# A change to a kernel

A Trainium2 kernel in raw Bass. Each change is traced through the code before it is run; then its result is given, and at the end why.

## The inputs

From the reference program:

~~~python
kernel_name = 'mk_macaron_d1_jaxref_r4_8cde1e'
~~~

The reference program's inputs, by name, type and shape:

~~~text
L0_attn_x: float32 [2, 2048, 256]
L0_attn_in_proj_w: float32 [1024, 256]
L0_attn_conv_w: float32 [512, 4]
L0_attn_conv_b: float32 [512]
L0_attn_x_proj_w: float32 [96, 512]
L0_attn_dt_proj_w: float32 [512, 64]
L0_attn_dt_proj_b: float32 [512]
L0_attn_A_log: float32 [512, 16]
L0_attn_D: float32 [512]
L0_attn_out_proj_w: float32 [256, 512]
L0_attn_c_fc_w: float32 [512, 256]
L0_attn_c_proj_w: float32 [256, 512]
L0_ffn_gate_w: float32 [8, 256]
L0_ffn_gate_b: float32 [8]
L0_ffn_W1: float32 [8, 256, 1024]
L0_ffn_b1: float32 [8, 1024]
L0_ffn_W2: float32 [8, 1024, 256]
L0_ffn_b2: float32 [8, 256]
~~~

## The kernel

This version passes the check below. Parts that the changes do not touch are left out, as marked.

~~~python
import concourse.bass as bass
from concourse import mybir
from contextlib import ExitStack
FP32 = mybir.dt.float32
FP32R = mybir.dt.float32r
BF16 = mybir.dt.bfloat16
U32 = mybir.dt.uint32
ALU = mybir.AluOpType
ACT = mybir.ActivationFunctionType
AX = mybir.AxisListType
P = 128
TOKENS, D = 4096, 256
BATCH = 2
TT = TOKENS // P
DK = D // P
EXPERTS, FF, TOPK = 8, 1024, 2
CAP = 640
ROWS_E = TOPK * CAP
BLOCKS = EXPERTS * ROWS_E // P
CH = 256
CPE = ROWS_E // CH
CHT = CH // P
NCHUNK = EXPERTS * CPE
FK = FF // P
FP = FK // 2
DROPPED = 20000
LN_EPS = 1e-5
RMS_EPS = 1.1920928955078125e-07
DI, DS, DC, DR = 512, 16, 4, 64
EK = DI // P
CT = 512
CTT = CT // P
MCH = TOKENS // CT
XPR = DR + 2 * DS
W_IN, W_XP = 0, DK * 2 * DI
W_DT = W_XP + EK * XPR
W_OUT = W_DT + DI
W_FC = W_OUT + EK * D
W_PJ = W_FC + DK * 2 * D
W_ALL = W_PJ + EK * D
C_CW, C_CB, C_DB, C_D, C_AL, C_ALL = 0, 4, 5, 6, 7, 7 + DS
def sem_maker(nc, C, tag):
    def get(name, own=False):
        full = f"{tag}_{name}" if own else f"{tag[0]}_{name}"
        if full not in C["sems"]:
            C["sems"][full] = C["whole"].enter_context(nc.semaphore(full))
        return C["sems"][full]
    return get
def buf_maker(nc, ctx, tag):
    return lambda name, shape, dt=FP32: ctx.enter_context(nc.sbuf_tensor(f"{tag}_{name}", shape, dt))
def chain(eng, sem, before=0):
    count = [0]
    def link(instruction):
        count[0] += 1
        instruction.then_inc(sem, 1)
        eng.wait_ge(sem, before + count[0])
    return link
def route(nc, tag, X, C, PS, R, raw, W1, W2, xrows, yrows, x_dram, zero_rows):
    ctx = ExitStack()
    with ctx:
        sem, sb = sem_maker(nc, C, tag), buf_maker(nc, ctx, tag)
# ... lines 62 to 64 left out
        NX = 4
# ... lines 66 to 79 left out
        kept = sb("kept", [P, TOPK, EXPERTS])
# ... lines 81 to 93 left out
        GT, NH = 4, 4
# ... lines 95 to 111 left out
        QUARTERS, HALVES = 4, 2
        Q = TT // QUARTERS
# ... lines 114 to 119 left out
            def store(h):
                for g in range(NX):
                    sp.wait_ge(xn_ok, h * NX + (g + 1))
                    sp.dma_start(xrows[bass.ds(h * (NX * 4 * P) + g * 4 * P, 4 * P), :].rearrange("(t p) d -> p t d", p=P),
                                 xn[:, g, :, :]).then_inc(xn_out[g], 16)
# ... lines 125 to 146 left out
        def _(dve):
            V = nc.vector
# ... lines 149 to 158 left out
            def normed(out, t):
                return V.tensor_scalar(out, X[:, bass.ds(t, 1), :].rearrange("p o d -> p (o d)"),
                                       mean[:, bass.ds(t, 1)], rstd[:, bass.ds(t, 1)], ALU.subtract, ALU.mult)
            def statistics(q):
# ... lines 163 to 166 left out
                LINKS = 6
# ... lines 168 to 179 left out
            def norm(h, quarter):
                dve.wait_ge(rstd_ok, h * 2 + (quarter + 1))
                for g in (2 * quarter, 2 * quarter + 1):
                    dve.wait_ge(xn_free, h * NX + (g + 1))
                    dve.wait_ge(tp_ok, h * NX + (g + 1))
                    for a in range(4):
                        last = normed(xn[:, g, a, :], h * (2 * Q) + (g * 4 + a))
                    last.then_inc(xn_ok, 1)
# ... lines 188 to 228 left out
            for c in range(TOPK):
                link(V.tensor_tensor(w1[:, :, :], pos[:, c, :, :],
                                     base[:, c, :].unsqueeze(1).to_broadcast([P, TT, EXPERTS]), ALU.add))
                link(V.tensor_tensor(w1[:, :, :], w1[:, :, :], oh[:, c, :, :], ALU.mult))
                link(V.tensor_reduce(slot[:, c, :], w1[:, :, :], AX.X, ALU.add))
# ... lines 234 to 237 left out
            flat = lambda a: a[:, :, :].rearrange("p c t -> p (c t)")
            link(V.tensor_tensor(flat(low_u), flat(slot_u), masks[:, 0, :].bitcast(U32), ALU.bitwise_and))
            link(V.tensor_copy(low[:, :, :], low_u[:, :, :]))
            link(V.tensor_tensor(high[:, :, :], slot[:, :, :], low[:, :, :], ALU.subtract))
# ... lines 242 to 244 left out
            with dve.Fori(0, TT // (NH * GT), 1) as i:
                for g in range(NH):
                    dve.wait_ge(hot_used, i * NH + (g + 1))
                    for a in range(GT):
                        for c in range(TOPK):
                            t = bass.ds(i * (NH * GT) + (g * GT + a), 1)
                            last = V.tensor_scalar(inlow[:, g, a, c, :], count_b[:, :], low[:, c, t], None, ALU.is_equal)
                    dve.wait_ge(abs_ok, i * (2 * NH) + (2 * g + 2))
                    for c in range(TOPK):
                        no = tile_no[:, c, bass.ds(i * (NH * GT) + g * GT, GT)]
                        last = V.tensor_tensor(inblock[:, g, c, :, 0, :], hot[:, g, c, :, :],
                                               no.unsqueeze(2).to_broadcast([P, GT, BLOCKS]), ALU.mult)
                    last.then_inc(hot_ok, 1)
            dve.wait_ge(tab_ok, 1)
# ... lines 259 to 262 left out
            link(V.tensor_copy(R["dest"][:, :], tab[:, 1, :]))
            both = masks[:, 1, 0:1].bitcast(U32).to_broadcast([P, BLOCKS])
            V.tensor_tensor(R["token"][:, :], R["dest"][:, :], both, ALU.bitwise_and)
        @block.gpsimd
        def _(gp):
            G = nc.gpsimd
# ... lines 269 to 276 left out
            with gp.Fori(0, QUARTERS, 1) as q:
                gp.wait_ge(var_ok, q + 1)
                rs = rstd[:, bass.ds(q * Q, Q)]
                G.tensor_tensor(rs, rs, mhalf[:, 0:Q], ALU.pow).then_inc(rstd_ok, 1)
            gp.wait_ge(place_ok, 1)
            with gp.Fori(0, TT // (NH * GT), 1) as i:
                for g in range(NH):
                    gp.wait_ge(hot_used, i * NH + (g + 1))
                    for c in range(TOPK):
                        t = bass.ds(i * (NH * GT) + g * GT, GT)
                        last = G.tensor_tensor(hot[:, g, c, :, :], count[:, 0:BLOCKS].unsqueeze(1).to_broadcast([P, GT, BLOCKS]),
                                               high[:, c, t].unsqueeze(2).to_broadcast([P, GT, BLOCKS]), ALU.subtract)
                    last.then_inc(apart_ok, 1)
        @block.scalar
        def _(act):
            with act.Fori(0, HALVES, 1) as h:
                for pair in range(0, NX, 2):
                    for g in range(2):
                        act.wait_ge(tp_ok, h * NX + (pair + g + 1 + TP0))
                        nc.scalar.activation(xnT[:, g, :, :], PS[:, 2 * g:2 * g + 2, :], ACT.Copy).then_inc(xnT_ok, 1)
                    for g in range(2):
                        act.wait_ge(lgp_ok, h * NX + (pair + g + 1))
                        nc.scalar.activation(lg[:, bass.ds(h * (NX * 4) + (pair + g) * 4, 4), :],
                                             PS[:, 4 + g, 0:4 * EXPERTS].rearrange("p (t e) -> p t e", e=EXPERTS),
                                             ACT.Copy).then_inc(lg_ok, 1)
            act.wait_ge(sh_ok, 1)
            nc.scalar.activation(lg[:, :, :], lg[:, :, :], ACT.Exp).then_inc(ex_ok, 1)
            with act.Fori(0, TT // (NH * GT), 1) as i:
                for g in range(NH):
# ... lines 306 to 308 left out
                    act.wait_ge(abs_ok, i * (2 * NH) + (2 * g + 1))
                    nc.scalar.activation(one, one, ACT.Relu, scale=-1.0, bias=1.0).then_inc(abs_ok, 1)
                    act.wait_ge(abs_ok, i * (2 * NH) + (2 * g + 2))
                    nc.scalar.activation(inblock[:, g, :, :, 1, :].rearrange("p c a s -> p (c a) s"), one, ACT.Copy,
                                         scale=part_no[:, :]).then_inc(block_ok, 1)
        @block.tensor
        def _(pe):
# ... lines 316 to 353 left out
def load_quarter(sp, W1, W2, raw, e, q):
    if q < 2:
        return sp.dma_start(raw[:, q, :], W1[bass.ds(e, 1), q * P:(q + 1) * P, :].rearrange("o p f -> p (o f)"))
    src = W2[bass.ds(e, 1), (q - 2) * 4 * P:(q - 1) * 4 * P, :].rearrange("o (j p) d -> p (o j) d", p=P)
    return sp.dma_start(raw[:, q, :].rearrange("p (j d) -> p j d", d=D), src)
def experts(nc, tag, C, PS, R, raw, xrows, yrows, W1, W2, b2):
    ctx = ExitStack()
    with ctx:
        sem, sb = sem_maker(nc, C, tag), buf_maker(nc, ctx, tag)
# ... lines 363 to 370 left out
        ysb = sb("ysb", [P, 2, CHT, D])
        gix = sb("gix", [P, 2, CHT], U32)
        six = sb("six", [P, 2, CHT], U32)
        b2_all = sb("b2", [P, EXPERTS, D])
        b2_in = sem("b2_in")
# ... lines 376 to 385 left out
        TURN = 2 * CPE
        Y0, YB0, YF0 = 1, 2, 2
        def chunks(eng, step):
            with eng.Fori(0, EXPERTS // 2 - 1, 1) as i:
                for c in range(TURN):
                    step(i, c, False)
            for c in range(TURN):
                step(EXPERTS // 2 - 1, c, True)
        def rows_of(eng, i, e2):
            return eng.value_load(R["rows"][0:1, bass.ds(i * 2 + e2, 1)], min_val=0, max_val=ROWS_E)
        def if_taken(eng, rows, c, work, signal):
            j = c % CPE
            if j < 2:
                return work()
            eng.sem_inc(passed, 1)
            with eng.If(rows > j * CH):
                work()
            with eng.Else():
                for s, so_far, n in signal:
                    eng.wait_ge(s, so_far)
                    eng.sem_inc(s, n)
        @block.sync
        def _(sp):
            def load_w(e, q):
                load_quarter(sp, W1, W2, raw, e, q).then_inc(wraw[q], 16)
            sp.dma_start(b2_all[:, :, :].rearrange("p e d -> p (e d)"), b2.to_broadcast([P, EXPERTS * D])).then_inc(b2_in, 16)
            def step(i, c, last):
                e2, j = divmod(c, CPE)
                if j < 4 and not (last and e2 == 1):
                    sp.wait_ge(wl_ok, i * 8 + (4 * e2 + j + 1))
                    load_w(i * 2 + (e2 + 1), j)
            chunks(sp, step)
        @block.gpsimd
        def _(gp):
            G = nc.gpsimd
            last_token, last_dest = gp.to_reg(TOKENS - 1), gp.to_reg(TOPK * TOKENS - 1)
            def indices(i, c, buffer, table, done):
                G.tensor_copy(buffer[:, c % 2, :], R[table][:, bass.ds(i * (TURN * CHT) + c * CHT, CHT)]).then_inc(done, 1)
                gp.wait_ge(done, i * TURN + (c + 1))
                gp.sem_inc(carried, 1)
            def gather(i, c):
                indices(i, c, gix, "token", gx_ok)
                for t in range(CHT):
                    G.indirect_dma_start(out=xin[:, c % 2, t, :], out_offset=None, in_=xrows,
                                         in_offset=bass.IndirectOffsetOnAxis(ap=gix[:, c % 2, t:t + 1], axis=0),
                                         bounds_check=last_token, oob_is_err=False).then_inc(xin_ok[c % 2], 16)
            def scatter(i, c):
                indices(i, c, six, "dest", sx_ok)
                for t in range(CHT):
                    G.indirect_dma_start(out=yrows, out_offset=bass.IndirectOffsetOnAxis(ap=six[:, c % 2, t:t + 1], axis=0),
                                         in_=ysb[:, c % 2, t, :], in_offset=None, bounds_check=last_dest,
                                         oob_is_err=False).then_inc(stored[c % 2], 16)
            def step(i, c, first=False, last=False):
                if not (last and c + 3 >= TURN):
                    gp.wait_ge(xT_ok, i * TURN + (c + 2))
                    gather(i, c + 3)
                if not first:
                    gp.wait_ge(stored[(c - 1) % 2], i * (16 * CHT * CPE) + 16 * CHT * ((c - 1) // 2 + 1))
                    gp.sem_inc(ysb_free, 1)
                gp.wait_ge(yb_ok, i * TURN + (c + 1 + YB0))
                scatter(i, c)
# ... lines 447 to 458 left out
        def _(pe):
            M = nc.tensor.matmul
            pe.sem_inc(y_ok, Y0)
            def turn(i, c, first=False):
                pe.wait_ge(xin_ok[c % 2], i * (16 * CHT * CPE) + 16 * CHT * (c // 2 + 1))
                if not first:
                    pe.wait_ge(xl_ok, i * TURN + c)
                for k in range(DK):
                    for t in range(CHT):
                        last = nc.tensor.transpose(PS[:, B_XT, k * CH + t * P:k * CH + (t + 1) * P],
                                                   xin[:, c % 2, t, k * P:(k + 1) * P], C["ident"][:, :])
                last.then_inc(xT_ok, 1)
            rows = [None]
            def up(i, c, first=False):
                e2, j = divmod(c, CPE)
                w = e2 % 2
                if j == 0:
                    pe.wait_ge(wl_ok, i * 8 + (4 * e2 + 2))
                pe.wait_ge(xl_ok, i * TURN + (c + 1))
                if_taken(pe, rows[0], c, lambda: up_products(i, c, w, first), [(s1_ok, i * (TURN * FP) + c * FP, FP)])
            def up_products(i, c, w, first):
                for pair in range(FP):
                    if not first:
                        pe.wait_ge(u_ok, i * (TURN * FP) + ((c - 1) * FP + pair + 1))
                    for m in range(2):
                        f = slice((2 * pair + m) * P, (2 * pair + m + 1) * P)
                        terms = [(wx[:, w, k, f], rx[:, c % 2, k, :]) for k in range(DK)
                                 for wx, rx in ((wh, xh), (wh, xl), (wl, xh))]
                        for n, (a, r) in enumerate(terms):
                            last = M(PS[:, B_S1 + pair, m * CH:(m + 1) * CH], a, r, start=(n == 0), stop=(n == len(terms) - 1))
                    last.then_inc(s1_ok, 1)
            def down(i, c):
                e2, j = divmod(c, CPE)
                w = e2 % 2
                if j == 0:
                    pe.wait_ge(wl_ok, i * 8 + (4 * e2 + 4))
                pe.wait_ge(hl_ok, i * (TURN * FP) + (c + 1) * FP)
                pe.wait_ge(yb_ok, i * TURN + (c - 1 + YB0))
                if_taken(pe, rows[0], c, lambda: down_products(c, w), [(y_ok, i * TURN + (c + Y0), 1)])
            def down_products(c, w):
                for t in range(CHT):
                    ts = slice(t * P, (t + 1) * P)
                    terms = [(hx[:, c % 2, f, ts], wx[:, w, 2 + f // 4, (f % 4) * D:(f % 4 + 1) * D])
                             for f in range(FK) for hx, wx in ((hh, wh), (hl, wh), (hh, wl))]
                    for n, (a, r) in enumerate(terms):
                        last = M(PS[:, B_Y + c % 2, t * D:(t + 1) * D], a, r, start=(n == 0), stop=(n == len(terms) - 1))
                last.then_inc(y_ok, 1)
# ... lines 506 to 508 left out
            def step(i, c, last):
                if c % CPE == 0:
                    rows[0] = rows_of(pe, i, c // CPE)
                if not (last and c + 2 >= TURN):
                    turn(*((i, c + 2) if c + 2 < TURN else (i + 1, c + 2 - TURN)))
                if not (last and c + 1 >= TURN):
                    up(*((i, c + 1) if c + 1 < TURN else (i + 1, c + 1 - TURN)))
                down(i, c)
            chunks(pe, step)
        @block.scalar
        def _(act):
            A = nc.scalar.activation
            def split_w(e2, i, q):
                act.wait_ge(wraw[q], i * 32 + 16 * (e2 + 1))
                A(wh[:, e2 % 2, q, :], raw[:, q, :], ACT.Copy).then_inc(wh_ok, 1)
            def rows(i, c):
                act.wait_ge(xT_ok, i * TURN + (c + 1))
                A(xh[:, c % 2, :, :].rearrange("p k c -> p (k c)"), PS[:, B_XT, :], ACT.Copy).then_inc(xh_ok, 1)
            taken = [None]
            def hidden(i, c):
                if_taken(act, taken[0], c, lambda: high(i, c), [(hh_ok, i * (TURN * FP) + c * FP, FP)])
            def high(i, c):
                for pair in range(FP):
                    act.wait_ge(u_ok, i * (TURN * FP) + (c * FP + pair + 1))
                    A(hh[:, c % 2, 2 * pair:2 * pair + 2, :], u[:, pair, :, :], ACT.Relu).then_inc(hh_ok, 1)
# ... lines 534 to 538 left out
            def step(i, c, last):
                e2, j = divmod(c, CPE)
                if j == 0:
                    taken[0] = rows_of(act, i, e2)
                if not (last and c + 2 >= TURN):
                    act.wait_ge(s1_ok, i * (TURN * FP) + (c + 1) * FP)
                    rows(*((i, c + 2) if c + 2 < TURN else (i + 1, c + 2 - TURN)))
                act.wait_ge(y_ok, i * TURN + (c + Y0))
                if not (last and c + 1 >= TURN):
                    hidden(*((i, c + 1) if c + 1 < TURN else (i + 1, c + 1 - TURN)))
                if j >= 1 and not (last and e2 == 1):
                    split_w(*((1, i) if e2 == 0 else (0, i + 1)), j - 1)
            chunks(act, step)
        @block.vector
        def _(dve):
            V = nc.vector
            dve.sem_inc(yb_ok, YB0)
            dve.sem_inc(ysb_free, YF0)
            def split_w(e2, i, q):
                dve.wait_ge(wh_ok, i * 8 + (4 * e2 + q + 1))
                V.tensor_tensor(wl[:, e2 % 2, q, :], raw[:, q, :], wh[:, e2 % 2, q, :].bitcast(FP32), ALU.subtract).then_inc(wl_ok, 1)
            def rows(i, c):
                dve.wait_ge(xh_ok, i * TURN + (c + 1))
                V.tensor_tensor(xl[:, c % 2, :, :].rearrange("p k c -> p (k c)"), PS[:, B_XT, :],
                                xh[:, c % 2, :, :].rearrange("p k c -> p (k c)").bitcast(FP32), ALU.subtract).then_inc(xl_ok, 1)
            taken = [None]
            def hidden(i, c):
                if_taken(dve, taken[0], c, lambda: bias_and_low(i, c),
                         [(u_ok, i * (TURN * FP) + c * FP, FP), (hl_ok, i * (TURN * FP) + c * FP, FP)])
            def bias_and_low(i, c):
                e2 = c // CPE
                def bias(pair):
                    dve.wait_ge(s1_ok, i * (TURN * FP) + (c * FP + pair + 1))
                    b1 = C["b1"][:, bass.ds(i * (2 * FK) + (e2 * FK + 2 * pair), 2)]
                    V.tensor_tensor(u[:, pair, :, :], PS[:, B_S1 + pair, :].rearrange("p (m c) -> p m c", m=2),
                                    b1.unsqueeze(2).to_broadcast([P, 2, CH]), ALU.add).then_inc(u_ok, 1)
                def low(pair):
                    dve.wait_ge(hh_ok, i * (TURN * FP) + (c * FP + pair + 1))
                    V.scalar_tensor_tensor(hl[:, c % 2, 2 * pair:2 * pair + 2, :], u[:, pair, :, :], 0.0,
                                           hh[:, c % 2, 2 * pair:2 * pair + 2, :].bitcast(FP32), ALU.max, ALU.subtract).then_inc(hl_ok, 1)
# ... lines 579 to 583 left out
            def out(i, c):
                e2 = c // CPE
                dve.wait_ge(y_ok, i * TURN + (c + 1 + Y0))
                dve.wait_ge(ysb_free, i * TURN + (c - 1 + YF0))
                b2 = b2_all[:, bass.ds(i * 2 + e2, 1), :].rearrange("p o d -> p (o d)")
                V.tensor_tensor(ysb[:, c % 2, :, :], PS[:, B_Y + c % 2, :].rearrange("p (t d) -> p t d", t=CHT),
                                b2.unsqueeze(1).to_broadcast([P, CHT, D]), ALU.add).then_inc(yb_ok, 1)
            for q in range(4):
                split_w(0, 0, q)
# ... lines 593 to 610 left out
def combine(nc, tag, C, X, R, yrows, out_dram):
    ctx = ExitStack()
    with ctx:
        sem, sb = sem_maker(nc, C, tag), buf_maker(nc, ctx, tag)
        NB, GT = 4, 4
# ... lines 616 to 619 left out
        GROUPS = TT // GT
        @block.sync
        def _(sp):
            with sp.Fori(0, GROUPS // NB, 1) as i:
                for b in range(NB):
                    sp.wait_ge(added, i * NB + (b + 1))
                    for c in range(TOPK):
                        src = yrows[bass.ds(i * (NB * GT * P) + (b * GT * P + c * TOKENS), GT * P), :]
                        sp.dma_start(got[:, b, c, :, :], src.rearrange("(t p) d -> p t d", p=P)).then_inc(landed[b], 16)
        @block.vector
        def _(dve):
            V = nc.vector
            dve.sem_inc(added, NB)
            with dve.Fori(0, GROUPS // NB, 1) as i:
                for b in range(NB):
                    dve.wait_ge(landed[b], i * (16 * TOPK) + 16 * TOPK)
                    for c in range(TOPK):
                        if c > 0:
                            dve.wait_ge(done, i * NB + (b + 1))
                        for a in range(GT):
                            t = bass.ds(i * (NB * GT) + (b * GT + a), 1)
                            x = X[:, t, :].rearrange("p o d -> p (o d)")
                            last = V.scalar_tensor_tensor(x, got[:, b, c, a, :], R["w"][:, c, t], x, ALU.mult, ALU.add)
                        last.then_inc(done if c == 0 else added, 1)
        @block.scalar
        def _(act):
            for q in range(GROUPS):
                act.wait_ge(added, NB + (q + 1))
                act.dma_start(out_dram[q * GT * P:(q + 1) * GT * P, :].rearrange("(t p) d -> p t d", p=P),
                              X[:, q * GT:(q + 1) * GT, :]).then_inc(stored, 16)
            act.wait_ge(stored, 16 * GROUPS)
def mamba(nc, X, C, PS, R, yrows, mamba_w, mamba_c, bc_dram):
    ctx = ExitStack()
    with ctx:
        sem, sb = sem_maker(nc, C, "m"), buf_maker(nc, ctx, "m")
        MW = sb("MW", [P, W_ALL])
        mc = sb("mc", [P, EK, C_ALL])
        A = sb("A", [P, EK, DS])
        skip = sb("skip", [P, EK, P])
        taps = sb("taps", [P, EK, DC, P])
        mask = sb("mask", [P, MCH + 1], U32)
        fmask = sb("fmask", [P, MCH])
        st = sb("st", [P, 2 * CTT, 6])
        tk = sb("tk", [P, 5, TT])
        nmean, rstd, rrms, shift, rshift = (tk[:, n, :] for n in range(5))
        var = sb("var", [P, 2, 2 * CTT])
        mhalf = sb("mhalf", [P, 2, 2 * CTT])
        XI = sb("XI", [P, EK, DC - 1 + CT])
        U = sb("U", [P, 2, EK, CT])
        T3 = sb("T3", [P, EK, CT])
        HID = sb("HID", [P, EK, CT])
        xrT = sb("xrT", [P, DK, CT])
        hT = sb("hT", [P, DK, CT])
        XR = sb("XR", [P, CTT, D])
        XP = sb("XP", [P, CTT, D])
        ssq = sb("ssq", [P, CTT])
        SZ = sb("SZ", [P, 2, EK, CT])
        DT = sb("DT", [P, EK, CT])
        DTU = sb("DTU", [P, EK, CT])
        dB = sb("dB", [P, 2, 2, CT])
        G = sb("G", [P, 2, 2, CT])
        ST = sb("ST", [P, DS, EK])
        NBC = 4
        BC = sb("BC", [P, NBC, 2, CT])
        sp1 = sb("sp1", [P, 2, CT])
        XD = sb("XD", [P, CT])
        w_in, mc_in, dch, a_raw, a_ok, diag_ok = (sem(n) for n in ("w_in", "mc_in", "dch", "a_raw", "a_ok", "diag_ok"))
        var_ok, pow_ok, stat_ok, w_in2 = (sem(n) for n in ("var_ok", "pow_ok", "stat_ok", "w_in2"))
        landed, joined, join_ch, stat_ch = [sem(f"landed{b}") for b in range(2)], sem("joined"), sem("join_ch"), sem("stat_ch")
        f_w, f_r = sem("f_w"), sem("f_r")
        k_w, k_r = sem("k_w"), sem("k_r")
        xr_ok, tail_ok, u_ok, sz_ok = sem("xr_ok"), sem("tail_ok"), sem("u_ok"), sem("sz_ok")
        sp_exp, sp_ln, dt_ok, dtu_ok = (sem(n) for n in ("sp_exp", "sp_ln", "dt_ok", "dtu_ok"))
        bc_out = sem("bc_out")
        b_in, c_in = ([sem(f"{n}_in{b}") for b in range(NBC)] for n in "bc")
        dA_ok, dB_ok, scanned, g_ok, g_read, kept = (sem(n) for n in ("dA_ok", "dB_ok", "scanned", "g_ok", "g_read", "kept"))
        yz_ok, xn_ok, sq_ok, v_ok, rs_ok, hr_ok, q_ok, xa_ok = (sem(n) for n in (
            "yz_ok", "xn_ok", "sq_ok", "v_ok", "rs_ok", "hr_ok", "q_ok", "xa_ok"))
        block = ctx.enter_context(nc.Block())
        B_F, B_K, B_DA, B_H, B_Y = 0, 1, 2, 4, 6
        PAIRS = EK // 2
        STEPS = PAIRS * DS
        F_USE = {use: n for n, use in enumerate(
            [("T", 0), ("T", 1), ("x", 0), ("x", 1), ("c", 0), ("x", 2), ("x", 3), ("c", 1), ("z", 0), ("c", 2), ("c", 3),
             ("z", 1), ("z", 2), ("z", 3), ("xp", 0), ("dt", 0), ("dt", 1), ("dt", 2), ("dt", 3)])}
        K_USE = {use: n for n, use in enumerate(
            [("out", 0), ("out", 1), ("T", 0), ("T", 1), ("fc", 0), ("fc", 1), ("fc", 2), ("fc", 3), ("pj", 0), ("pj", 1)])}
        NF, NK = len(F_USE), len(K_USE)
        KR0, XA0 = 1, 1
        ON_PE, ON_ACT, ON_DVE, ON_POOL = range(4)
        _ = None
        EARLY = {
            ("xr", 0): (_, 1, _, _), ("T", 0): (3, 3, _, _), ("T", 1): (4, 4, _, _), ("x", 0): (5, 5, _, _), ("x", 1): (6, 6, _, _),
            ("c", 0): (7, 7, _, _), ("x", 2): (8, 8, _, _), ("x", 3): (9, 9, _, _), ("c", 1): (10, 10, _, _), ("z", 0): (11, 11, _, _),
            ("c", 2): (12, 12, _, _), ("c", 3): (14, 14, _, _), ("z", 1): (15, 15, _, _), ("z", 2): (17, 17, _, _),
            ("z", 3): (18, 18, _, _), ("silu", 0): (_, 18, _, _), ("xp", 0): (21, 21, _, _), ("dt", 0): (23, 23, _, _),
            ("dt", 1): (24, 24, _, _), ("sp", 0): (_, 25, _, _), ("add", 0): (_, _, _, 27), ("du", 0): (_, _, _, 28),
        }
        LATE = {
            ("dt", 2): (1, 1, _, _), ("dt", 3): (2, 2, _, _), ("sp", 1): (_, 3, _, _), ("add", 1): (_, _, _, 5),
            ("du", 1): (_, _, _, 6), ("xn", 0): (_, 29, _, _),
        }
        BACK = {
# ... lines 723 to 727 left out
        SEND_AT = 26
        def run(eng, turn, front, back, last_yz):
            for p in EARLY:
                front(p, 0, 0)
            turn(0, 0, True, False)
            with eng.Fori(0, MCH // 2 - 1, 1) as i:
                turn(i * 2 + 1, 1, True, True)
                turn(i * 2 + 2, 0, True, True)
            turn(MCH - 1, 1, False, True)
            last_yz()
            for p in BACK:
                back(p, MCH - 1, 1)
        def items(engine, n, k, par, has_front, has_back, front, back):
            for p in LATE:
                if LATE[p][engine] == n:
                    front(p, k, par)
            for p in EARLY:
                if EARLY[p][engine] == n and has_front:
                    front(p, k + 1, 1 - par)
            for p in BACK:
                if BACK[p][engine] == n and has_back:
                    back(p, k - 1, 1 - par)
        def outputs(b):
            return (G, dB)[b][:, :, :, :].rearrange("p a e (h d) -> p (a e h) d", d=D)
        def is_first(k):
            return isinstance(k, int) and k == 0
        def f_bank(k, use, rows=P):
            second = is_first(k) and use in F_USE and F_USE[use] % 2 == 1
            return PS[0:rows, B_K if second else B_F, :]
        def k_bank():
            return PS[:, B_K, :]
        def weights(at, width, tile, lo, n):
            return MW[:, at + tile * width + lo:at + tile * width + lo + n]
        @block.sync
        def _(sp):
            def load_outputs(m, b):
                for c in range(TOPK):
                    src = yrows[bass.ds(m * (2 * CT) + (b * CT + c * TOKENS), CT), :]
                    sp.dma_start(outputs(b)[:, c * CTT:(c + 1) * CTT, :], src.rearrange("(t p) d -> p t d", p=P)).then_inc(landed[b], 16)
            sp.dma_start(mc[:, :, :], mamba_c).then_inc(mc_in, 16)
# ... lines 768 to 770 left out
            sp.dma_start(MW[:, W_XP:], mamba_w[:, W_XP:]).then_inc(w_in2, 16)
            with sp.Fori(1, MCH // 2, 1) as m:
                for b in range(2):
                    sp.wait_ge(joined, m * 2 + (b - 1))
                    load_outputs(m, b)
            def load(k, p, s):
                n = p * DS + s
                for j, landed, used in ((0, b_in, dB_ok), (1, c_in, g_ok)):
                    if n >= NBC or not is_first(k):
                        sp.wait_ge(used, k * STEPS + (n - NBC + 1))
                    src = bc_dram[bass.ds(k, 1), j, s:s + 1, :].rearrange("o q t -> (o q) t")
                    sp.dma_start(BC[:, s % NBC, j, :], src.to_broadcast([P, CT])).then_inc(landed[s % NBC], 16)
            def send(k):
                sp.wait_ge(f_r, k * NF + (F_USE["xp", 0] + 1))
                sp.dma_start(bc_dram[bass.ds(k, 1), :, :, :].rearrange("o j s t -> (o j s) t"),
                             XD[DR:XPR, :]).then_inc(bc_out, 16)
            def front(p, k, par):
                if p == ("xp", 0):
                    send(k)
            def turn(k, par, has_front, has_back):
                sp.wait_ge(bc_out, k * 16 + 16)
                for p in range(PAIRS):
                    for s in range(DS):
                        load(k, p, s)
                        if p * DS + s == SEND_AT and has_front:
                            send(k + 1)
            run(sp, turn, front, lambda p, k, par: None, lambda: None)
        @block.tensor
        def _(pe):
            M = nc.tensor.matmul
            pe.sem_inc(k_r, KR0)
            pe.wait_ge(w_in, 16)
            def front(p, k, par):
                kind, n = p
                if p not in F_USE:
                    return
                if is_first(k) and kind != "dt":
                    if F_USE[p] >= 2:
                        pe.wait_ge(f_r, F_USE[p] - 1)
# ... lines 810 to 820 left out
                elif kind == "c":
# ... lines 822 to 824 left out
                    for t in range(DC):
                        last = M(f_bank(k, p), taps[:, n, t, :], XI[:, n, t:t + CT], start=(t == 0), stop=(t == DC - 1))
                elif kind == "xp":
                    pe.wait_ge(w_in2, 16)
                    pe.wait_ge(u_ok, k + 1)
                    for e in range(EK):
                        last = M(f_bank(k, p, XPR), weights(W_XP, XPR, e, 0, XPR), U[:, par, e, :], start=(e == 0), stop=(e == EK - 1))
                elif kind == "dt":
                    pe.wait_ge(f_r, k * NF + (F_USE["xp", 0] + 1))
                    last = M(f_bank(k, p), MW[0:DR, W_DT + n * P:W_DT + (n + 1) * P], XD[0:DR, :], start=True, stop=True)
                last.then_inc(f_w, 1)
            def back(p, k, par):
# ... lines 837 to 855 left out
                last.then_inc(k_w, 1)
            def turn(k, par, has_front, has_back):
                for p in range(PAIRS):
                    for s in range(DS):
                        n = p * DS + s
                        items(ON_PE, n, k, par, has_front, has_back, front, back)
                        if s == 0:
                            pe.wait_ge(u_ok, k + 1)
                            if not (is_first(k) and p == 0):
                                pe.wait_ge(yz_ok, k * 2 + p)
                            for j in range(2):
                                M(PS[:, B_Y + j, :], skip[:, 2 * p + j, :], U[:, par, 2 * p + j, :], start=True, stop=False)
                        pe.wait_ge(g_ok, k * STEPS + (n + 1))
                        for j in range(2):
                            last = M(PS[:, B_Y + j, :], C["ident"][:, :], G[:, s % 2, j, :], start=False, stop=(s == DS - 1))
                        last.then_inc(g_read, 1)
            run(pe, turn, front, back, lambda: None)
        @block.scalar
        def _(act):
            def F(out, in_, func, **kw):
                return nc.scalar.activation(out, in_, func, **kw)
            def exp_set():
                act.preload_act_table_set("natural_log_exp_and_others")
# ... lines 879 to 881 left out
            def row(k, t):
                return X[:, bass.ds(k * CTT + t, 1), :].rearrange("p o d -> p (o d)")
            def col(a, k, t):
                return a[:, bass.ds(k * CTT + t, 1)]
            def front(p, k, par):
                kind, n = p
                if p in F_USE:
                    act.wait_ge(f_w, k * NF + (F_USE[p] + 1))
                if kind == "xr":
                    act.wait_ge(stat_ok, k + 1)
                    for t in range(CTT):
                        last = F(XR[:, t, :], row(k, t), ACT.Identity, scale=col(rrms, k, t), bias=col(rshift, k, t))
                    last.then_inc(xr_ok, 1)
                elif kind == "T":
                    F(xrT[:, n, :], f_bank(k, p), ACT.Copy).then_inc(f_r, 1)
                    if n == 1 and not is_first(k):
                        F(XI[:, :, 0:DC - 1], XI[:, :, CT:], ACT.Copy, scale=fmask[:, bass.ds(k, 1)]).then_inc(tail_ok, 1)
                elif kind == "x":
                    act.wait_ge(tail_ok, k + 1)
                    F(XI[:, n, DC - 1:], f_bank(k, p), ACT.Copy).then_inc(f_r, 1)
                elif kind == "c":
                    if not (isinstance(k, int) and k < 2):
                        act.wait_ge(dtu_ok, k * 2 - 2)
                        act.wait_ge(g_read, k * STEPS - (2 * STEPS - DS - 1))
                    F(U[:, par, n, :], f_bank(k, p), ACT.Identity, bias=mc[:, n, C_CB:C_CB + 1]).then_inc(f_r, 1)
                elif kind == "z":
                    if not (isinstance(k, int) and k < 2):
                        act.wait_ge(yz_ok, k * 2 - 2)
                    F(SZ[:, par, n, :], f_bank(k, p), ACT.Copy).then_inc(f_r, 1)
                elif kind == "silu":
                    act.wait_ge(f_r, k * NF + (F_USE["z", 3] + 1))
# ... lines 913 to 915 left out
                elif kind == "xp":
                    if not is_first(k):
                        act.wait_ge(bc_out, k * 16)
                    F(XD[0:XPR, :], f_bank(k, p, XPR), ACT.Copy).then_inc(f_r, 1)
                elif kind == "dt":
                    if n % 2 == 0:
                        if not is_first(k):
# ... lines 923 to 928 left out
                elif kind == "sp":
                    act.wait_ge(f_r, k * NF + (F_USE["dt", 2 * n + 1] + 1))
                    F(sp1[:, :, :], sp1[:, :, :], ACT.Exp, scale=-1.0).then_inc(sp_exp, 1)
                    act.wait_ge(sp_exp, k * 2 + (n + 1))
                    F(sp1[:, :, :], sp1[:, :, :], ACT.Ln, bias=1.0).then_inc(sp_ln, 1)
                elif kind == "xn":
                    act.wait_ge(xa_ok, k * 2 + XA0)
                    for t in range(CTT):
                        last = F(XP[:, t, :], row(k, t), ACT.Identity, scale=col(rstd, k, t), bias=col(shift, k, t))
                    last.then_inc(xn_ok, 1)
            def back(p, k, par):
                kind, n = p
                if kind == "sq":
                    act.wait_ge(k_r, k * NK + 2 + KR0)
                    for t in range(CTT):
                        last = F(XR[:, t, :], XP[:, t, :], ACT.Square, accum_out=ssq[:, t:t + 1])
                    last.then_inc(sq_ok, 1)
                elif kind == "hr":
                    act.wait_ge(rs_ok, k + 1)
                    for t in range(CTT):
                        last = F(XR[:, t, :], XP[:, t, :], ACT.Copy, scale=ssq[:, t:t + 1])
                    last.then_inc(hr_ok, 1)
                elif kind == "T":
                    act.wait_ge(k_w, k * NK + (K_USE[p] + 1))
                    F(hT[:, n, :], k_bank(), ACT.Copy).then_inc(k_r, 1)
                elif kind == "fc":
                    act.wait_ge(k_w, k * NK + (K_USE[p] + 1))
                    F(HID[:, n, :], k_bank(), ACT.Relu).then_inc(k_r, 1)
                elif kind == "q":
                    act.wait_ge(k_r, k * NK + (K_USE["fc", 2 * n + 1] + 1 + KR0))
                    F(HID[:, 2 * n:2 * n + 2, :], HID[:, 2 * n:2 * n + 2, :], ACT.Square).then_inc(q_ok, 1)
            def decay(k, p, s):
                if is_first(k) and p == 0 and s == 0:
                    act.wait_ge(a_ok, 1)
                if s == 0:
                    act.wait_ge(dt_ok, k * 2 + (p + 1))
                for j in range(2):
                    e, n = 2 * p + j, p * DS + s
                    if not (is_first(k) and n == 0):
                        act.wait_ge(scanned, k * (2 * STEPS) + (2 * (n - 1) + j + 1))
                    F(PS[:, B_DA + j, :], DT[:, e, :], ACT.Exp, scale=A[:, e, s:s + 1]).then_inc(dA_ok, 1)
            def turn(k, par, has_front, has_back):
                if is_first(k):
                    decay(k, 0, 0)
                for p in range(PAIRS):
                    for s in range(DS):
                        n = p * DS + s
                        if n + 1 < STEPS:
                            decay(k, (n + 1) // DS, (n + 1) % DS)
                        elif has_front:
                            decay(k + 1, 0, 0)
                        items(ON_ACT, n, k, par, has_front, has_back, front, back)
            run(act, turn, front, back, lambda: None)
        @block.gpsimd
        def _(gp):
            G_ = nc.gpsimd
            gp.sem_inc(xa_ok, XA0)
            def factors(call, n, chunks):
                sl = bass.ds(n * CTT, chunks * CTT)
                gp.wait_ge(var_ok, call + 1)
                G_.tensor_tensor(tk[:, 1:3, sl], tk[:, 1:3, sl], mhalf[:, :, 0:chunks * CTT], ALU.pow).then_inc(pow_ok, 1)
                gp.wait_ge(pow_ok, call * 3 + 1)
                G_.tensor_tensor(rrms[:, sl], rrms[:, sl], rstd[:, sl], ALU.mult).then_inc(pow_ok, 1)
                G_.tensor_tensor(shift[:, sl], nmean[:, sl], rstd[:, sl], ALU.mult).then_inc(pow_ok, 1)
                gp.wait_ge(pow_ok, call * 3 + 3)
                G_.tensor_tensor(rshift[:, sl], nmean[:, sl], rrms[:, sl], ALU.mult).then_inc(stat_ok, chunks)
            factors(0, 0, 1)
            factors(1, 1, 1)
            with gp.Fori(1, MCH // 2, 1) as m:
                factors(m + 1, m * 2, 2)
            def front(p, k, par):
                kind, n = p
                es = slice(2 * n, 2 * n + 2)
                if kind == "add":
                    gp.wait_ge(sp_ln, k * 2 + (n + 1))
                    G_.tensor_tensor(DT[:, es, :], DT[:, es, :], sp1[:, :, :], ALU.add).then_inc(dt_ok, 1)
                elif kind == "du":
                    gp.wait_ge(u_ok, k + 1)
                    gp.wait_ge(dt_ok, k * 2 + (n + 1))
                    G_.tensor_tensor(DTU[:, es, :], DT[:, es, :], U[:, par, es, :], ALU.mult).then_inc(dtu_ok, 1)
            def back(p, k, par):
                kind, n = p
                if kind == "v":
                    gp.wait_ge(v_ok, k + 1)
                    G_.tensor_tensor(ssq[:, :], ssq[:, :], mhalf[:, 0, 0:CTT], ALU.pow).then_inc(rs_ok, 1)
                elif kind == "xa":
                    gp.wait_ge(k_r, k * NK + (n + 1 + KR0))
                    x = X[:, bass.ds(k * CTT + 2 * n, 2), :]
                    G_.tensor_tensor(x, x, XP[:, 2 * n:2 * n + 2, :], ALU.add).then_inc(xa_ok, 1)
            def turn(k, par, has_front, has_back):
                if is_first(k):
                    gp.wait_ge(joined, MCH)
                for p in range(PAIRS):
                    es = slice(2 * p, 2 * p + 2)
                    gp.wait_ge(dtu_ok, k * 2 + (p + 1))
                    for s in range(DS):
                        n = p * DS + s
                        gp.wait_ge(b_in[s % NBC], k * (16 * STEPS // NBC) + 16 * (n // NBC + 1))
                        if not (is_first(k) and n < 2):
                            gp.wait_ge(scanned, k * (2 * STEPS) + (2 * n - 2))
                        G_.tensor_tensor(dB[:, s % 2, :, :], DTU[:, es, :], BC[:, s % NBC, 0:1, :].to_broadcast([P, 2, CT]),
                                         ALU.mult).then_inc(dB_ok, 1)
                        items(ON_POOL, n, k, par, has_front, has_back, front, back)
            run(gp, turn, front, back, lambda: None)
        @block.vector
        def _(dve):
            V = nc.vector
            link = chain(dve, dch)
            V.memset(mhalf[:, :, :], -0.5)
            V.memset(fmask[:, :], 1.0)
            link(V.memset(mask[:, :].bitcast(mybir.dt.int32), -1))
            V.memset(ST[:, :, :], 0.0)
            V.memset(XI[:, :, 0:DC - 1], 0.0).then_inc(tail_ok, 1)
            for k in range(0, MCH, MCH // BATCH):
                V.memset(fmask[:, k:k + 1], 0.0)
                link(V.memset(mask[:, k:k + 1].bitcast(mybir.dt.int32), 0))
            def tile(k, t, n=1):
                x = X[:, bass.ds(k * CTT + t, n), :]
                return x.rearrange("p o d -> p (o d)") if n == 1 else x
            def join(m, b):
                n = m * 2 + b
                jlink = chain(dve, join_ch, n * TOPK)
                dve.wait_ge(landed[b], m * (16 * TOPK) + 16 * TOPK)
                for c in range(TOPK):
                    for t in range(CTT):
                        last = V.scalar_tensor_tensor(tile(n, t), outputs(b)[:, c * CTT + t, :], R["w"][:, c, bass.ds(n * CTT + t, 1)],
                                                      tile(n, t), ALU.mult, ALU.add)
                    jlink(last)
                dve.sem_inc(joined, 1)
            LINKS = 10
            def statistics(call, n, chunks):
                slink = chain(dve, stat_ch, call * LINKS)
                for t in range(chunks * CTT):
                    last = V.bn_stats(st[:, t, :], tile(n, t))
                slink(last)
                w = chunks * CTT
                mn, rs, rr = (a[:, bass.ds(n * CTT, w)] for a in (nmean, rstd, rrms))
                v, dif, s = var[:, 0, 0:w], var[:, 1, 0:w], st[:, 0:w, :]
                V.tensor_tensor(mn, s[:, :, 1], s[:, :, 4], ALU.add)
                V.tensor_tensor(dif, s[:, :, 1], s[:, :, 4], ALU.subtract)
                slink(V.tensor_tensor(v, s[:, :, 2], s[:, :, 5], ALU.add))
                slink(V.tensor_scalar(mn, mn, -0.5, None, ALU.mult))
                slink(V.tensor_tensor(dif, dif, dif, ALU.mult))
                slink(V.tensor_scalar(dif, dif, 0.25, None, ALU.mult))
                slink(V.scalar_tensor_tensor(v, v, 1.0 / D, dif, ALU.mult, ALU.add))
                slink(V.tensor_scalar(rs, v, LN_EPS, None, ALU.add))
                slink(V.reciprocal(rr, rs))
                slink(V.tensor_tensor(rr, rr, v, ALU.mult))
                slink(V.tensor_scalar(rr, rr, RMS_EPS, None, ALU.add))
                dve.sem_inc(var_ok, 1)
            def constants():
                dve.wait_ge(mc_in, 16)
                for e in range(EK):
                    for t in range(DC):
                        V.tensor_scalar(taps[:, e, t, :], C["ident"][:, :], mc[:, e, C_CW + t:C_CW + t + 1], None, ALU.mult)
                    last = V.tensor_scalar(skip[:, e, :], C["ident"][:, :], mc[:, e, C_D:C_D + 1], None, ALU.mult)
                last.then_inc(diag_ok, 1)
                dve.wait_ge(a_raw, 1)
                V.tensor_scalar(A[:, :, :], A[:, :, :], -1.0, None, ALU.mult).then_inc(a_ok, 1)
            constants()
            for b in range(2):
                join(0, b)
                statistics(b, b, 1)
            with dve.Fori(1, MCH // 2, 1) as m:
                for b in range(2):
                    join(m, b)
                statistics(m + 1, m * 2, 2)
            def gated(k, p, par):
                dve.wait_ge(sz_ok, k + 1)
                dve.wait_ge(g_read, k * STEPS + (p + 1) * DS)
                if p == 0 and not is_first(k):
                    dve.wait_ge(k_w, k * NK - (NK - 2))
                es = slice(2 * p, 2 * p + 2)
                V.tensor_tensor(T3[:, es, :], PS[:, B_Y:B_Y + 2, :], SZ[:, par, es, :], ALU.mult).then_inc(yz_ok, 1)
            def back(p, k, par):
                kind, n = p
                if kind == "out":
                    dve.wait_ge(xn_ok, k + 1)
                    dve.wait_ge(k_w, k * NK + (K_USE[p] + 1))
                    xp = XP[:, 2 * n:2 * n + 2, :]
                    V.tensor_tensor(xp, xp, k_bank().rearrange("p (t d) -> p t d", t=2), ALU.add).then_inc(k_r, 1)
                elif kind == "v":
                    dve.wait_ge(sq_ok, k + 1)
                    V.tensor_scalar(ssq[:, :], ssq[:, :], 1.0 / D, RMS_EPS, ALU.mult, ALU.add).then_inc(v_ok, 1)
                elif kind == "pj":
                    x = tile(k, 2 * n, 2)
                    dve.wait_ge(xa_ok, k * 2 + (n + 1 + XA0))
                    dve.wait_ge(k_w, k * NK + (K_USE[p] + 1))
                    V.tensor_tensor(x, x, k_bank().rearrange("p (t d) -> p t d", t=2), ALU.add).then_inc(k_r, 1)
            def turn(k, par, has_front, has_back):
                for p in range(PAIRS):
                    for s in range(DS):
                        n = p * DS + s
                        if not (is_first(k) and n == 0):
                            dve.wait_ge(kept, k * STEPS + n)
                        for j in range(2):
                            e = 2 * p + j
                            dve.wait_ge(dA_ok, k * (2 * STEPS) + (2 * n + j + 1))
                            if j == 0:
                                dve.wait_ge(dB_ok, k * STEPS + (n + 1))
                            V.tensor_tensor_scan(PS[:, B_H + j, :], PS[:, B_DA + j, :], dB[:, s % 2, j, :], ST[:, s, e:e + 1],
                                                 ALU.mult, ALU.add).then_inc(scanned, 1)
                        if s == 0 and p == 1:
                            gated(k, 0, par)
                        elif s == 0 and has_back:
                            gated(k - 1, 1, 1 - par)
                        dve.wait_ge(c_in[s % NBC], k * (16 * STEPS // NBC) + 16 * (n // NBC + 1))
                        dve.wait_ge(scanned, k * (2 * STEPS) + (2 * n + 2))
                        if not (is_first(k) and n < 2):
                            dve.wait_ge(g_read, k * STEPS + (n - 1))
                        V.tensor_tensor(G[:, s % 2, :, :], PS[:, B_H:B_H + 2, :], BC[:, s % NBC, 1:2, :].to_broadcast([P, 2, CT]),
                                        ALU.mult).then_inc(g_ok, 1)
                        V.tensor_tensor(ST[:, s, 2 * p:2 * p + 2].bitcast(U32), PS[:, B_H:B_H + 2, CT - 1].bitcast(U32),
                                        mask[:, bass.ds(k + 1, 1)].to_broadcast([P, 2]), ALU.bitwise_and).then_inc(kept, 1)
                        items(ON_DVE, n, k, par, has_front, has_back, None, back)
            run(dve, turn, lambda p, k, par: None, back, lambda: gated(MCH - 1, 1, 1))
def build(nc, x, gate, gate_b, b1, b2, w1, w2, mamba_w, mamba_c, out):
    ctx = ExitStack()
    with ctx:
        keep = buf_maker(nc, ctx, "keep")
        X = keep("X", [P, TT, D])
        C = {
            "whole": ctx, "sems": {},
            "ident": keep("ident", [P, P]), "upper": keep("upper", [P, P], BF16), "onesb": keep("onesb", [P, P], BF16),
            "gate": keep("gate", [P, DK, EXPERTS]), "gb": keep("gb", [P, EXPERTS]), "rank": keep("rank", [P, EXPERTS]),
            "region": keep("region", [P, EXPERTS]), "b1": keep("b1", [P, EXPERTS * FK]),
        }
        PS = ctx.enter_context(nc.psum_tensor("PS", [P, 8, 512], FP32))
        xrows = nc.dram_tensor("xrows", (TOKENS, D), FP32, kind="Internal").ap()
        yrows = nc.dram_tensor("yrows", (TOPK * TOKENS, D), FP32, kind="Internal").ap()
        setup(nc, C, gate, gate_b, b1)
        R = {"w": keep("w", [P, TOPK, TT])}
        tokens_to_experts(nc, "0", X, C, PS, R, xrows, yrows, w1, w2, b2, x)
        bc_dram = nc.dram_tensor("bc_rows", (MCH, 2, DS, CT), FP32, kind="Internal").ap()
        mamba(nc, X, C, PS, R, yrows, mamba_w, mamba_c, bc_dram)
        clear(nc, C, ("r", "e"))
        tokens_to_experts(nc, "1", X, C, PS, R, xrows, yrows, w1, w2, b2, None)
        combine(nc, "c1", C, X, R, yrows, out)
def tokens_to_experts(nc, n, X, C, PS, R, xrows, yrows, w1, w2, b2, x_dram):
    ctx = ExitStack()
    with ctx:
        sb = buf_maker(nc, ctx, f"layer{n}")
        R = dict(R, token=sb("token", [P, BLOCKS], U32), dest=sb("dest", [P, BLOCKS], U32),
                 rows=sb("rows", [P, EXPERTS], U32))
        raw = sb("raw", [P, 4, FF])
        route(nc, "r" + n, X, C, PS, R, raw, w1, w2, xrows, yrows, x_dram, x_dram is not None)
        experts(nc, "e" + n, C, PS, R, raw, xrows, yrows, w1, w2, b2)
def clear(nc, C, tags):
    numbers = sorted(h.num for name, h in C["sems"].items() if name.split("_")[0] in tags)
    with nc.Block() as block:
        @block.gpsimd
        def _(gp):
            start = 0
            for n in range(1, len(numbers) + 1):
                if n == len(numbers) or numbers[n] != numbers[n - 1] + 1:
                    gp.sem_clear(range(numbers[start], numbers[n - 1] + 1))
                    start = n
def setup(nc, C, gate, gate_b, b1):
    ctx = ExitStack()
    with ctx:
        sem = sem_maker(nc, C, "s")
        loaded, made = sem("loaded"), sem("made")
        ints = ctx.enter_context(nc.sbuf_tensor("ints", [P, 2, EXPERTS], mybir.dt.int32))
        block = ctx.enter_context(nc.Block())
        @block.sync
        def _(sp):
            sp.dma_start(C["gate"][:, :, :], gate).then_inc(loaded, 16)
            sp.dma_start(C["gb"][:, :], gate_b.to_broadcast([P, EXPERTS])).then_inc(loaded, 16)
            sp.dma_start(C["b1"][:, :], b1).then_inc(loaded, 16)
            sp.wait_ge(loaded, 48)
        @block.gpsimd
        def _(gp):
            G = nc.gpsimd
# ... lines 1202 to 1213 left out
def kernel(**inputs):
    import numpy as np
    import concourse.bacc as bacc
    from concourse import mybir as _mybir
    from concourse.bass_utils import run_bass_kernel_spmd as run
    def g(name):
        return np.asarray(inputs[name])
    def tiles(a):
        return np.ascontiguousarray(a.reshape(-1, P, a.shape[1]).transpose(1, 0, 2))
    def block_of(a):
        t = tiles(a)
        return t.reshape(P, -1)
# ... lines 1226 to 1244 left out
    for name, a in arrays.items():
        feed[name] = np.ascontiguousarray(a)
        args.append(nc.dram_tensor(name, a.shape, _mybir.dt.from_np(a.dtype), kind="ExternalInput").ap())
    args.append(nc.dram_tensor("out", (TOKENS, D), _mybir.dt.float32, kind="ExternalOutput").ap())
# ... lines 1249 to 1252 left out
~~~

## The check

Each version is built for the chip and then run in the instruction-level simulator with its race detector on. The run must end, and the outputs must be finite and agree with the reference within bounds. A version can fail by a data race, a semaphore race, a deadlock, NaN or inf, wrong values, a read of memory that it has not written, or a refusal by the build. The simulator fills memory that was never written with NaN and refuses most reads of bytes that still belong to an earlier tile.

## Change 1, to the kernel above

~~~diff
--- before.py
+++ after.py
@@ -1121,6 +1121,7 @@
                         n = p * DS + s
                         if not (is_first(k) and n == 0):
                             dve.wait_ge(kept, k * STEPS + n)
+                            dve.wait_ge(g_ok, k * STEPS + n)
                         for j in range(2):
                             e = 2 * p + j
                             dve.wait_ge(dA_ok, k * (2 * STEPS) + (2 * n + j + 1))
@@ -1132,14 +1133,14 @@
                             gated(k, 0, par)
                         elif s == 0 and has_back:
                             gated(k - 1, 1, 1 - par)
+                        dve.wait_ge(scanned, k * (2 * STEPS) + (2 * n + 2))
+                        V.tensor_tensor(ST[:, s, 2 * p:2 * p + 2].bitcast(U32), PS[:, B_H:B_H + 2, CT - 1].bitcast(U32),
+                                        mask[:, bass.ds(k + 1, 1)].to_broadcast([P, 2]), ALU.bitwise_and).then_inc(kept, 1)
                         dve.wait_ge(c_in[s % NBC], k * (16 * STEPS // NBC) + 16 * (n // NBC + 1))
-                        dve.wait_ge(scanned, k * (2 * STEPS) + (2 * n + 2))
                         if not (is_first(k) and n < 2):
                             dve.wait_ge(g_read, k * STEPS + (n - 1))
                         V.tensor_tensor(G[:, s % 2, :, :], PS[:, B_H:B_H + 2, :], BC[:, s % NBC, 1:2, :].to_broadcast([P, 2, CT]),
                                         ALU.mult).then_inc(g_ok, 1)
-                        V.tensor_tensor(ST[:, s, 2 * p:2 * p + 2].bitcast(U32), PS[:, B_H:B_H + 2, CT - 1].bitcast(U32),
-                                        mask[:, bass.ds(k + 1, 1)].to_broadcast([P, 2]), ALU.bitwise_and).then_inc(kept, 1)
                         items(ON_DVE, n, k, par, has_front, has_back, None, back)
             run(dve, turn, lambda p, k, par: None, back, lambda: gated(MCH - 1, 1, 1))
 def build(nc, x, gate, gate_b, b1, b2, w1, w2, mamba_w, mamba_c, out):
~~~

### Trace

1. Hunks, in order.
   - Hunk 1 adds `dve.wait_ge(g_ok, k * STEPS + n)` beside the `kept` wait, under the same guard `if not (is_first(k) and n == 0)`.
   - Hunk 2 moves the `ST` update (reads `PS` banks 4 and 5, column CT-1, and `mask`; writes `ST[:, s, 2p:2p+2]`; increments `kept`) ahead of the G product. It also moves the `scanned` wait ahead of the `c_in` wait. The G product (reads banks 4 and 5 and `BC`, writes `G[:, s % 2]`, increments `g_ok`) now comes last.
   - No shape, bank or buffer changes.

2. Does the moved `ST` update see finished scans? Each scan does `.then_inc(scanned, 1)`, two per step. With STEPS = 32, k = 0, n = 0, the wait is `scanned >= 2`. At k = 3, n = 17 it is 192 + 36 = 228, which is 6·32 + 2·18. At k = 7, n = 31 it is 448 + 64 = 512, the total. That wait now stands directly before the update, so both the bank reads and the write over `ST`, which the scans read as their initial value, follow completed scans. The G product comes after the same wait on the same queue, so it is covered too.

3. Can scan n+1 overwrite bank 4 or 5 while G product n still reads it? The old `kept` wait was met by an instruction behind the G product. The new one is met by an instruction in front of it, so `kept` alone no longer covers this. The Trainium skill's VectorE page warns that the DRAIN after each op is no visibility fence between two Vector instructions; its measurement is of a read after a write, but this write after a read too needs a wait or an explicit drain. The added wait supplies it:
   - k = 0, n = 1 asks `g_ok >= 1`, which is G product 0.
   - k = 0, n = 16 asks 16, products 0 to 15.
   - k = 1, n = 0 asks 32, all of turn 0.
   - k = 7, n = 31 asks 255, all but the last.
   The only incrementer is the one G product per step, so the count names exactly the product just before. The hazard is closed.

4. Can scan n+1 overwrite column CT-1 before `ST` update n has read it? `dve.wait_ge(kept, k * STEPS + n)` remains, with one increment per step. At k = 1, n = 0 it wants 32. `ST[:, s]` is next read as an initial value one turn later, behind many such waits. Ordered.

5. Is the guard right at the start? For k = 0, n = 0 no G product exists and no wait is made. Inside `Fori`, k is `i * 2 + 1` or `i * 2 + 2`, so `is_first` is False and the n = 0 wait asks 32 times k, already issued in the preceding turn. The last turn, `MCH - 1`, asks 224 at n = 0; seven turns give 224.

6. Could the new wait close a cycle? G product n waits on `c_in` and on `g_read >= k * STEPS + (n - 1)`.
   - The `c_in` load for n waits on `g_ok >= k*32 + n - 3`, that is, products up to n-4.
   - `g_read` at n-1 needs the PE to consume product n-2. The PE needs `g_ok`, plus at s = 0 `u_ok` and `yz_ok`.
   - At n = 16 the PE wants `yz_ok >= 2k + 1`, incremented by `gated(k, 0, par)`. That is issued after scan 16 and before G product 16, and waits for `g_read >= 32k + 16`, products 0 to 15. Those are issued by then, and scan 16's own `g_ok` wait needs only those same products.
   - PE `items` wait on VectorE too, through `yz_ok` and `k_r`, but the new wait asks only for G products already issued on VectorE's own queue.
   The Pool waits on `scanned` for `dB`, and ACT waits on `scanned` for `B_DA`. Neither waits on `kept`. Every target of the new wait was issued earlier on this queue, with its own waits unaffected by anything later. No cycle appears.

7. Do other readers rely on the old order? `kept` in this function is waited on only by the vector block in the printed lines. The sync load into `BC[:, s % NBC, 1]` and the PE matmuls on `G` wait on `g_ok`, which the G product still raises on its own completion. Overwriting `G[:, s % 2]` is held by the retained `g_read` wait: at n = 2 it asks 1, product 0 consumed. Parts of `back` for the PE are left out, but the change does not alter their counts.

8. PSUM collisions: ACT writes banks 2 and 3 for the next decay, and the PE writes 6 and 7 and banks 0 and 1. The moved update reads 4 and 5, touched only by VectorE in this phase. The operands are the old ones, legal as before: 4-byte words, one tensor from PSUM, output in SBUF. `mask[:, k + 1]` reaches index 8 of MCH + 1 = 9 columns, in bounds.

9. Semaphore race: `g_ok` has one incrementer in program order and is never cleared inside the loop, so the added self-wait can be met only by the intended increments.

10. Weighing: the riskiest new access is scan n+1's write of `B_H + j` against G product n's read, and `dve.wait_ge(g_ok, k * STEPS + n)` closes it. No fault was found, so the forecast is that the version passes.

Verdict before the run: it passes the check (chance of passing: 96 in 100).

### Result

The version passed the check. It also gave the right result on a Trainium2 chip.

## Why change 1 passed

A near version failed with a data race:

~~~text
PsumBankConflict: PSUM bank conflict (core 0): Activation READ(PS) and the earlier DVE READ(PS) both use PSUM bank 4, partitions 0-31, and nothing orders them: the earlier instruction is DVE instruction #784 and engine Activation is only synchronized with DVE instructions through #783.
Prior Instruction I-11510 : DVE TensorTensor wait:S[m_scanned]>=2 out=[dt.float32@m_G_set:[[2048, 128], [1, 1024]]] in=[dt.float32@PS_set+2048:[[4096, 128], [1, 1024]], dt.float32@m_BC_set+512:[[4096, 128], [0, 2], [1, 512]]] op=AluOpType.mult  update:S[m_g_ok]++1
[cut]
~~~

From that version to this one (the hunks that bear on the fault; 2 others are left out):

~~~diff
--- before.py
+++ after.py
@@ -967,6 +968,4 @@
                         act.wait_ge(scanned, k * (2 * STEPS) + (2 * (n - 1) + j + 1))
                     F(PS[:, B_DA + j, :], DT[:, e, :], ACT.Exp, scale=A[:, e, s:s + 1]).then_inc(dA_ok, 1)
-            def keep(k, p, s):
-                F(ST[:, s, 2 * p:2 * p + 2], PS[:, B_H:B_H + 2, CT - 1], ACT.Copy, scale=fmask[:, bass.ds(k + 1, 1)]).then_inc(kept, 1)
             def turn(k, par, has_front, has_back):
                 if is_first(k):
@@ -979,6 +978,4 @@
                         elif has_front:
                             decay(k + 1, 0, 0)
-                        if n + 1 < STEPS or has_front:
-                            keep(k, p, s)
                         items(ON_ACT, n, k, par, has_front, has_back, front, back)
             run(act, turn, front, back, lambda: None)
@@ -1123,4 +1122,5 @@
                         if not (is_first(k) and n == 0):
                             dve.wait_ge(kept, k * STEPS + n)
+                            dve.wait_ge(g_ok, k * STEPS + n)
                         for j in range(2):
                             e = 2 * p + j
@@ -1134,6 +1134,8 @@
                         elif s == 0 and has_back:
                             gated(k - 1, 1, 1 - par)
+                        dve.wait_ge(scanned, k * (2 * STEPS) + (2 * n + 2))
+                        V.tensor_tensor(ST[:, s, 2 * p:2 * p + 2].bitcast(U32), PS[:, B_H:B_H + 2, CT - 1].bitcast(U32),
+                                        mask[:, bass.ds(k + 1, 1)].to_broadcast([P, 2]), ALU.bitwise_and).then_inc(kept, 1)
                         dve.wait_ge(c_in[s % NBC], k * (16 * STEPS // NBC) + 16 * (n // NBC + 1))
-                        dve.wait_ge(scanned, k * (2 * STEPS) + (2 * n + 2))
                         if not (is_first(k) and n < 2):
                             dve.wait_ge(g_read, k * STEPS + (n - 1))
~~~

The easiest place to break was scan n+1 writing `PS[:, B_H + j, :]` while the G product of step n still reads it. With the `ST` update moved in front, `kept` no longer implies that the product has finished. `dve.wait_ge(g_ok, k * STEPS + n)` restores that: n = 1 in turn 0 asks 1, and the last step asks 224 + 31 = 255. The Trainium skill's VectorE page says the DRAIN does not make a same-engine read-after-write safe; the hazard here is a write after a read, which that measurement does not cover, and the code waits on the semaphore rather than rest on queue order.

The near version shows a different edge. Its `keep` ran on ScalarE and read `PS[:, B_H:B_H + 2, CT - 1]`. The message pairs an Activation read of bank 4 with DVE #784, whose wait `m_scanned` >= 2, operands and update `m_g_ok` are those of the first G product. ScalarE was ordered only through #783, likely the second scan. The PSUM page's rule is that two engines on one bank and quadrant collide, reads against reads included, and the message agrees.

Here the update is `V.tensor_tensor(ST[:, s, 2 * p:2 * p + 2].bitcast(U32), ...)` on VectorE, so the two readers of banks 4 and 5 sit on one engine and that pair cannot arise. The near run does not show what would happen without the `g_ok` wait in this version: not run.

The trace in hindsight. The forecast was right. Step 3 decided it: it saw that `kept` stopped covering the G product and recounted the `g_ok` targets, 1, 16, 32 and 255, which agree with the code. Step 8 gave the fact that matters for the near version, that banks 4 and 5 are "touched only by VectorE in this phase". Step 6 noted PE items and step 7 left-out parts of `back`; the result settles that nothing there breaks, in the simulator and in the chip run. Step 6's deadlock walk also fits the completed run.

To carry over. When a PSUM reader is reordered or moved to another engine, check that the semaphore guarding the next overwrite still covers the last reader, and that no second engine reads the same bank and quadrant unordered.
